# A change to a kernel

A Trainium2 kernel in Tile for eight cores. Each change is traced through the code before it is run; then its result is given, and at the end why.

## The inputs

From the reference program:

~~~python
kernel_name = 'mk_sandwich_d2_jaxref_r8_5852d9'
~~~

The reference program's inputs, by name, type and shape, before any split over the cores:

~~~text
L0_attn_x: bfloat16 [4, 512, 256]
L0_attn_Wq: bfloat16 [256, 2048]
L0_attn_Wk: bfloat16 [256, 2048]
L0_attn_Wv: bfloat16 [256, 2048]
L0_attn_Wo: bfloat16 [2048, 256]
L0_attn_betas: bfloat16 [1, 16, 1, 128]
L0_ffn_router_w: bfloat16 [8, 256]
L0_ffn_w_gate_up: bfloat16 [8, 256, 1024]
L0_ffn_w_down: bfloat16 [8, 512, 256]
L0_ffn_shared_gate_up: bfloat16 [256, 1024]
L0_ffn_shared_down: bfloat16 [512, 256]
L1_attn_Wq: bfloat16 [256, 256]
L1_attn_Wk: bfloat16 [256, 256]
L1_attn_Wv: bfloat16 [256, 256]
L1_attn_Wo: bfloat16 [256, 256]
L1_ffn_weight: bfloat16 [256, 256]
L1_ffn_scale_weight: bfloat16 [256]
L1_ffn_bias: bfloat16 [256]
~~~

## The kernel

This version passes the check below. Parts that the changes do not touch are left out, as marked.

~~~python
import contextlib
import ml_dtypes
import numpy as np
import concourse.bass as bass
import concourse.tile as tile
from concourse import mybir
from concourse.libnrt import PhysicalAddress
from concourse.replica_groups import get_dma_mask_from_physical, logical_to_physical_core_id
F32 = mybir.dt.float32
BF16 = mybir.dt.bfloat16
F16 = mybir.dt.float16
ALU = mybir.AluOpType
ACTF = mybir.ActivationFunctionType
AX = mybir.AxisListType
PSUM = bass.MemoryType.PSUM
NH = 8
EPS = 1e-5
CAP = 64
QSCALE = float(128 ** -0.5)
NEG = -1e30
def input_shard_spec():
    ab = ("core_a", "core_b")
    return {
        "L0_attn_x": (ab, None, None),
        "L0_attn_Wq": (None, "hbm"),
        "L0_attn_Wk": (None, "hbm"),
        "L0_attn_Wv": (None, "hbm"),
        "L0_attn_betas": (None, "hbm", None, None),
    }
def _consts():
# ... lines 31 to 34 left out
    mask8 = np.tile(mask, (1, 8))
# ... lines 36 to 43 left out
    base = np.tile((256 * (col // CAP) + col % CAP)[None, :], (128, 1))
    ch = np.concatenate([ident, base, tri, np.ones((128, 128))], axis=1).astype(np.float16)
    return cb, ch
def kernel(tc: tile.TileContext, ins: dict, outs: list) -> None:
    nc = tc.nc
# ... lines 49 to 53 left out
    with tc.sbuf_pool(name="persist", bufs=1) as P, tc.sbuf_pool(name="small", bufs=4) as S, contextlib.ExitStack() as ORDER, contextlib.ExitStack() as LATE, contextlib.ExitStack() as ATT:
        A = ATT.enter_context(tc.sbuf_pool(name="attn", bufs=1))
        W = ATT.enter_context(tc.sbuf_pool(name="work", bufs=2))
        x_sb = A.tile([128, 4, 256], BF16, name="x_sb")
# ... lines 58 to 60 left out
        ch = P.tile([128, 128 + 512 + 256], F16, name="ch")
        nc.sync.dma_start(out=ch[:], in_=chd[:, :])
        cb = P.tile([128, 128 + 512 + 32 + 384], BF16, name="cb")
# ... lines 64 to 66 left out
        ones16 = ch[:, 768:896]
        identb = cb[:, 0:128]
        maskb = cb[:, 128:640]
        cenb = [cb[:, 800:1056], cb[:, 672:928]]
        indb = cb[:, 640:672].rearrange("p (t j) -> p t j", t=4)
        def ldw(n, shape, src, pool=None, tag=None, bufs=None):
            kw = dict(tag=tag, bufs=bufs) if tag else {}
            w = (pool or P).tile(shape, BF16, name=n, **kw)
            nc.sync.dma_start(out=w[:], in_=src)
            return w
        pk2 = lambda a: a.rearrange("(p k) n -> p k n", k=2)
        big = dict(tag="w4k", bufs=7)
        wk = ldw("wk", [128, 2, 1024], pk2(ins["L0_attn_Wk"]), **big)
        nc.sync.dma_start(out=cb[:], in_=cbd[:, :])
        wq = ldw("wq", [128, 2, 1024], pk2(ins["L0_attn_Wq"]), **big)
        obetab = A.tile([128, 1024], BF16, name="obetab")
# ... lines 83 to 86 left out
        xres = P.tile([128, 2, 256], BF16, name="xres")
# ... lines 88 to 95 left out
        def ldgu(e, pool=None, **kw):
            wgu.append(ldw(f"wgu{e}", [128, 2, 1024], pk2(ins["L0_ffn_w_gate_up"][e]), pool, **kw))
        def lddn(e, pool=None):
            wdn.append(ldw(f"wdn{e}", [128, 4, 256], ins["L0_ffn_w_down"][e].rearrange("(p c) n -> p c n", c=4), pool))
        l1w = []
        for i, n in enumerate(("L1_attn_Wk", "L1_attn_Wv", "L1_attn_Wq", "L1_attn_Wo", "L1_ffn_weight")):
            l1w.append(ldw(f"l1w{i}", [128, 2, 256], ins[n].rearrange("(k p) n -> p k n", p=128)))
        scw = P.tile([128, 2], BF16, name="scw")
        nc.sync.dma_start(out=scw[:], in_=ins["L1_ffn_scale_weight"].rearrange("(k p) -> p k", p=128), allow_slow_non_contiguous=True)
        bias1 = ldw("bias1", [128, 256], ins["L1_ffn_bias"].rearrange("(a n) -> a n", a=1).broadcast_to([128, 256]))
        for e in range(4):
            ldgu(e, **big)
# ... lines 108 to 111 left out
        epst = P.tile([128, 1], F32, name="epst")
        v.memset(epst[:], EPS)
        mhalf = P.tile([128, 1], F32, name="mhalf")
        v.memset(mhalf[:], -0.5)
        dummy = P.tile([128, 1], F32, name="dummy")
        def stats(srcs):
            n = len(srcs)
            mv = S.tile([128, n, 2], F32, tag="mv", name="mv")
            for i, a in enumerate(srcs):
                st = S.tile([128, 6], F32, tag="st", name="st")
                v.bn_stats(st[:], a)
                v.bn_aggr(mv[:, i, :], st[:])
            r = S.tile([128, n], F32, tag="rs", name="rs")
            s.activation(r[:], mv[:, :, 1], ACTF.Abs_reciprocal_sqrt, bias=epst[:])
            return mv, r
        def normalize(dst, src, mv, r, i):
            v.tensor_scalar(dst, src, mv[:, 0:1], r[:, i : i + 1], ALU.subtract, ALU.mult)
        def scale_x(t, x, mean):
            nm = S.tile([128, 1], F32, tag=f"nm{t}", name="nm")
            g.tensor_scalar(nm[:], mean, -2.0 / 256, 0.0, ALU.mult, ALU.add)
            g.tensor_scalar(xsc[:, t, :], x, 2.0 / 256, nm[:], ALU.mult, ALU.add)
        class AddLN:
            def __init__(self, t, op, xin, xout, vin):
                self.t, self.op, self.xin, self.xout, self.vin = t, op, xin[:, t, :], xout[:, t, :], vin
            def one(self, n):
                return S.tile([128, 1], F32, tag=f"{n}{self.t}", name=n)
            def stat_sums(self):
                self.st = S.tile([128, 6], F32, tag="st", name="st")
                v.bn_stats(self.st[:], self.op)
            def stat(self, sums=True):
                if sums:
                    self.stat_sums()
                self.mv = S.tile([128, 2], F32, tag=f"mv{self.t}", name="mv")
                v.bn_aggr(self.mv[:], self.st[:])
                self.r = self.one("r")
                s.activation(self.r[:], self.mv[:, 1:2], ACTF.Abs_reciprocal_sqrt, bias=epst[:])
                self.c, self.mx = self.one("c"), self.one("mx")
                g.tensor_tensor(self.c[:], self.mv[:, 0:1], self.r[:], ALU.mult)
                g.tensor_tensor(self.mx[:], self.c[:], mvx[:, self.t, 0:1], ALU.add)
                self.mx = self.mx[:]
            def cov(self):
                self.c2 = self.one("c2")
                junk = S.tile([128, 256], BF16, tag="lnjunk", bufs=1, name="lnjunk")
                v.scalar_tensor_tensor(junk[:], self.op, 1.0, xsc[:, self.t, :], ALU.mult, ALU.mult, accum_out=self.c2[:])
            def var_w(self):
                self.w = self.one("w")
                v.scalar_tensor_tensor(self.w[:], self.mv[:, 1:2], self.r[:], self.c2[:], ALU.mult, ALU.add)
            def var(self, w=True):
                if w:
                    self.var_w()
                self.v, self.r2 = self.one("v"), self.one("r2")
                v.scalar_tensor_tensor(self.v[:], self.w[:], self.r[:], self.vin, ALU.mult, ALU.add)
                s.activation(self.r2[:], self.v[:], ACTF.Abs_reciprocal_sqrt, bias=epst[:])
            def add(self):
                v.scalar_tensor_tensor(self.xout, self.op, self.r[:], self.xin, ALU.mult, ALU.add)
            def norm(self, xn):
                v.tensor_scalar(xn, self.xout, self.mx, self.r2[:], ALU.subtract, ALU.mult)
            def drop_mean(self, scaled=True):
                if scaled:
                    scale_x(self.t, self.xout, self.mx)
                nc_ = self.one("ncs")
                g.tensor_scalar(nc_[:], self.c[:], -1.0, 0.0, ALU.mult, ALU.add)
                g.tensor_scalar(self.xout, self.xout, 1.0, nc_[:], ALU.mult, ALU.add)
        mvx = P.tile([128, 2, 2], F32, name="mvx")
        xsc = P.tile([128, 2, 256], BF16, name="xsc")
        xnT = P.tile([128, 2, 512], F16, name="xnT")
        attT = P.tile([128, 8, NH, 64], BF16, name="attT")
        x1 = P.tile([128, 2, 256], F32, name="x1")
        xn2 = P.tile([128, 2, 256], F16, name="xn2")
        xn2T = P.tile([128, 2, 256], F16, name="xn2T")
        wkv = P.tile([128, 2, 512], BF16, name="wkv")
        woz = P.tile([128, 2, 512], BF16, name="woz")
        wqT = P.tile([128, 2, 256], BF16, name="wqT")
        wfT = P.tile([128, 2, 256], BF16, name="wfT")
        l1T = [wkv[:, :, 0:256], wkv[:, :, 256:512], wqT[:], woz[:, :, 0:256], wfT[:]]
        tri1 = P.tile([128, 128], F16, name="tri1")
        rwT = P.tile([128, 2, 8], BF16, name="rwT")
        hTs = P.tile([128, 4, 256], BF16, name="hTs")
        xs = P.tile([128, 2, 256], F16, name="xs")
        iota8 = P.tile([128, 8], mybir.dt.uint32, name="iota8")
        p1s = [P.tile([128, 512], F16, name=f"p1{t}") for t in range(2)]
        ohs = P.tile([128, 2, 8], F16, name="ohs")
        slots = [P.tile([128, 1], F32, name=f"slot{t}") for t in range(2)]
        most = P.tile([1, 1], mybir.dt.int32, name="most")
        with (
            tc.tile_pool(name="pp", bufs=4, space=PSUM) as PP,
            tc.tile_pool(name="pm", bufs=1, space=PSUM) as PM,
            tc.tile_pool(name="dr", bufs=1, space=bass.MemoryType.DRAM) as DR,
        ):
            scf = P.tile([128, 2], F32, name="scf")
            g.tensor_copy(scf[:], scw[:])
            rowm = P.tile([128, 2], F32, name="rowm")
            memp = [PM.tile([128, 4, 128], F32, name=f"memp{i}") for i in range(2)]
            def fill(n, tile=None):
                fl = fl0 if tile else PM.tile([128, 512], F32, tag="tp", bufs=2, name="fl")[:]
                for i in range(n):
                    pe.matmul(fl, ident16, iota512, start=True, stop=True, skip_group_check=True)
            fl0 = memp[0][:].rearrange("p a n -> p (a n)")
            ORDER.enter_context(tc.manual_schedule())
            v.memset(xnT[:, 0, :], 1.0)
            for i in range(7):
                pe.matmul(fl0, xnT[:, 0, 0:128], xnT[:, 0, :], start=True, stop=True, skip_group_check=True)
            s.activation(dummy[:], epst[:], ACTF.Abs_reciprocal_sqrt)
            mv4 = S.tile([128, 4, 2], F32, name="mv4", bufs=1)
            r4 = S.tile([128, 4], F32, name="r4", bufs=1)
            pT = A.tile([128, 4, NH, 64], F16, name="pT")
            def ln_stats(t):
                st = S.tile([128, 6], F32, tag="st", name="st")
                v.bn_stats(st[:], x_sb[:, t, :])
                v.bn_aggr(mv4[:, t, :], st[:])
# ... lines 222 to 224 left out
            nm3, ss3 = [S.tile([128, 1], F32, name=n, bufs=1) for n in ("nm3", "ss3")]
            junk3 = W.tile([128, 256], BF16, tag="e1", name="junk3")
# ... lines 227 to 233 left out
            def ln_norm(t):
                xn = W.tile([128, 256], F16, tag="xn", bufs=2, name="xn")
                if t < 3:
                    normalize(xn[:], x_sb[:, t, :], mv4[:, t, :], r4, t)
                else:
                    v.tensor_scalar(xn[:], x_sb[:, t, :], nm3[:], r4[:, t : t + 1], ALU.add, ALU.mult)
                xns.append(xn)
                tp = PM.tile([128, 2, 128], F16, tag="tp", bufs=2, name="tp")
                for k in range(2):
                    pe.transpose(tp[:, k, :], xn[:, k::2], ident16)
                tps.append(tp)
            ln_norm(0)
            for t in range(4):
# ... lines 247 to 252 left out
            qT = A.tile([128, NH, 512], BF16, name="qT")
            kT = A.tile([128, NH, 512], BF16, name="kT")
            sk = A.tile([128, 4, NH, 128], BF16, name="sk")
            sqT = A.tile([128, 4, NH, 128], BF16, name="sqT")
            skT = A.tile([128, 4, NH, 128], BF16, name="skT")
            vb = A.tile([128, 4, 1024], BF16, name="vb")
            vd = A.tile([128, 4, 1024], BF16, name="vd")
            zb = A.tile([128, NH, 8], BF16, name="zb")
            rk = A.tile([128, 4, NH], F32, name="rk")
            nrk = A.tile([128, 4, NH], F32, name="nrk")
            rqb = A.tile([128, 4, NH], BF16, name="rqb")
            rq = A.tile([128, 4, NH], F32, name="rq")
            rqT = A.tile([32, 128], BF16, name="rqT")
            rqd = DR.tile([32, 128], BF16, name="rqd")
            betab = A.tile([128, 1024], BF16, name="betab")
            nident = A.tile([128, 128], BF16, name="nident")
            mems, nsk, nA = [None] * 8, [None] * 4, [None] * 8
            t4 = lambda a: a.rearrange("p (t n) -> p t n", t=4)
            ke = [None] * NH
            def kproj(h):
                ps = PP.tile([128, 512], F32, tag="pp", name="pk")
                for k in range(2):
                    pe.matmul(ps[:], wk[:, k, h * 128 : (h + 1) * 128], xnT[:, k, :], start=(k == 0), stop=(k == 1))
                e = W.tile([128, 512], BF16, tag="e", bufs=3, name="e")
                s.activation(e[:], ps[:], ACTF.Exp)
                e1 = W.tile([128, 512], BF16, tag="e1", name="e1")
                s.activation(kT[:, h, :], ps[:], ACTF.Identity, bias=1.0)
                v.tensor_scalar(e1[:], e[:], 1.0, None, ALU.min)
                ke[h] = e1
            def ksig(h):
                e1 = ke[h]
                v.tensor_tensor(skT[:, :, h, :], t4(e1[:]), t4(kT[:, h, :]), ALU.max)
            def ktrans(h):
                tp = PM.tile([128, 4, 128], BF16, tag="tp", bufs=2, name="tpk")
                for t in range(4):
                    pe.transpose(tp[:, t, :], skT[:, t, h, :], identb)
                v.tensor_copy(sk[:, :, h, :], tp[:])
            qe = [None] * NH
            def qproj(h):
                ps = PP.tile([128, 512], F32, tag="pp", name="pq")
                for k in range(2):
                    pe.matmul(ps[:], wq[:, k, h * 128 : (h + 1) * 128], xnT[:, k, :], start=(k == 0), stop=(k == 1))
                e = W.tile([128, 512], BF16, tag="e", bufs=3, name="eq")
                s.activation(e[:], ps[:], ACTF.Exp)
                (v.tensor_copy if h >= 6 else s.copy)(qT[:, h, :], ps[:])
                q1 = W.tile([128, 512], BF16, tag="q1", bufs=3, name="q1")
                g.tensor_scalar(q1[:], qT[:, h, :], 1.0, 1.0, ALU.mult, ALU.add)
                qe[h] = (e, q1)
            qs1 = [None] * NH
            def qsig_a(h):
                qs1[h] = W.tile([128, 512], BF16, tag="e1", name="eq1")
                v.tensor_scalar(qs1[h][:], qe[h][0][:], 1.0, None, ALU.min)
            def qsig_b(h):
                v.tensor_tensor(sqT[:, :, h, :], t4(qe[h][1][:]), t4(qs1[h][:]), ALU.max)
            def zsums():
                zp = PP.tile([128, NH, 8], F32, tag="pp", name="zp")
                for h in range(NH):
                    for t in range(4):
                        pe.matmul(zp[:, h, :], sk[:, t, h, :], indb[:, t, :], start=(t == 0), stop=(t == 3), skip_group_check=True)
                v.tensor_scalar(zb[:], zp[:], 1.0 / 128, None, ALU.add)
            def denominators(src, dst, dp):
                for t in range(4):
                    for h in range(NH):
                        c0 = t * 64 + h * 8
                        pe.matmul(dp[:, c0 : c0 + 8], src[:, t, h, :], zb[:, h, :], start=True, stop=True, skip_group_check=True)
                for a in range(2):
                    w = dp[a * 64 : a * 64 + 64, a : a + 264].rearrange("p (t x) -> p t x", x=66)[:, :, 0:64]
                    v.reciprocal(dst[a * 64 : a * 64 + 64, :, :], w.rearrange("p t (h j) -> p t h j", j=8)[:, :, :, 0])
            def mk_nsk(t, eng):
                nsk[t] = A.tile([128, NH, 128], BF16, tag="nsk", bufs=3, name="nsk")
                eng.tensor_tensor(nsk[t][:], sk[:, t], nrk[:, t].unsqueeze(2).broadcast_to([128, NH, 128]), ALU.mult)
            vvs = {}
            def vproj_a(t, c):
                cs = slice(c * 512, (c + 1) * 512)
                ps = PP.tile([128, 512], F32, tag="pp", name="pv")
                for k in range(2):
                    pe.matmul(ps[:], xnT[:, k, t * 128 : (t + 1) * 128], wv[:, k, cs], start=(k == 0), stop=(k == 1))
                vv = W.tile([128, 512], BF16, tag="vv", bufs=3, name="vv")
                s.copy(vv[:], ps[:])
                vvs[t, c] = vv
            def vproj_b(t, c, vd_eng=None):
                cs, vv = slice(c * 512, (c + 1) * 512), vvs[t, c]
                v.tensor_tensor(vb[:, t, cs], vv[:], betab[:, cs], ALU.mult)
                (vd_eng or (v if c else g)).tensor_tensor(vd[:, t, cs], vv[:], obetab[:, cs], ALU.mult)
            def mk_nA(t, dve=(), halves=(0, 1), later=None):
                js = [j for j in (2 * t, 2 * t + 1) if 1 <= j <= 6]
                for j in js if 0 in halves else ():
                    nA[j] = A.tile([128, NH, 128], BF16, tag="nA", bufs=5, name="nA")
                for gg in halves:
                    tiles = {j: PP.tile([128, 4, 128], F32, tag="pp", name="aps") for j in js}
                    for hh in range(4):
                        h = gg * 4 + hh
                        for j in js:
                            q0 = (j % 2) * 64
                            pe.matmul(tiles[j][:, hh, :], sk[q0 : q0 + 64, t, h, :], nsk[t][q0 : q0 + 64, h, :], start=True, stop=True, skip_group_check=True)
                    for j in js:
                        args = (v.tensor_copy if j in dve else s.copy, nA[j][:, gg * 4 : gg * 4 + 4, :], tiles[j][:])
                        if later is None:
                            args[0](*args[1:])
                        else:
                            later.append(args)
            def chain_b(j):
                t, q0 = j // 2, (j % 2) * 64
                for h in range(NH):
                    pe.matmul(memp[h // 4][:, h % 4, :], sk[q0 : q0 + 64, t, h, :], vb[q0 : q0 + 64, t, h * 128 : (h + 1) * 128], start=(j == 0 and h % 4 == 0), stop=False, skip_group_check=True)
            def chain_a(j):
                if j > 0:
                    for h in range(NH):
                        pe.matmul(memp[h // 4][:, h % 4, :], nA[j][:, h, :], mems[j][:, h, :], start=False, stop=False, skip_group_check=True)
                mems[j + 1] = A.tile([128, NH, 128], BF16, tag="mem", bufs=7, name="mem")
                s.copy(mems[j + 1][:, 0:4, :], memp[0][:])
                (s.copy if j > 2 else v.tensor_copy)(mems[j + 1][:, 4:8, :], memp[1][:])
            sms = [None] * 4
            def soft_mm(t):
                sc = PP.tile([128, NH, 64], F32, tag="pp", name="sc")
                pe.matmul(sc[:].rearrange("p h n -> p (h n)"), identb, maskb, start=True, stop=False, skip_group_check=True)
                for h in range(NH):
                    for a in range(2):
                        c0 = t * 128 + a * 64
                        pe.matmul(sc[a * 64 : a * 64 + 64, h, :], qT[:, h, c0 : c0 + 64], kT[:, h, c0 : c0 + 64], start=False, stop=(h == NH - 1), skip_group_check=True)
                sms[t] = sc
            mxs = [None] * 4
            def soft_mx(t):
                mxs[t] = S.tile([128, NH], BF16, tag="mx", name="mx")
                v.tensor_reduce(mxs[t][:], sms[t][:], AX.X, ALU.max)
            def soft_sub(t):
                pe.matmul(sms[t][:], nident[:], mxs[t][:].unsqueeze(2).broadcast_to([128, NH, 64]), start=False, stop=True, skip_group_check=True)
            def soft_e(t):
                ex = W.tile([128, NH, 64], F16, tag="d", bufs=3, name="ex")
                s.activation(ex[:], sms[t][:], ACTF.Exp, scale=QSCALE)
                sms[t] = ex
            def soft_b(t):
                ex = sms[t]
                sm = S.tile([128, NH], F32, tag="sm", name="sm")
                v.tensor_reduce(sm[:], ex[:], AX.X, ALU.add)
                rs = S.tile([128, NH], F32, tag="rsm", name="rsm")
                v.reciprocal(rs[:], sm[:])
                pn = W.tile([128, NH, 64], F16, tag="pn", name="pn")
                g.tensor_tensor(pn[:], ex[:], rs[:].unsqueeze(2).broadcast_to([128, NH, 64]), ALU.mult)
                sms[t] = pn
            def soft_c(t, eng):
                pn = sms[t]
                tp = PM.tile([128, NH, 64], F16, tag="tp", bufs=2, name="tpp")
                for h in range(NH):
                    for a in range(2):
                        q0 = a * 64
                        pe.transpose(tp[q0 : q0 + 64, h, :], pn[q0 : q0 + 64, h, :], ident16[q0 : q0 + 64, q0 : q0 + 64])
                eng(pT[:, t], tp[:])
            def rows_out():
                tp = PM.tile([32, 128], BF16, tag="tp", bufs=2, name="rqp")
                pe.transpose(tp[:], rqb[:].rearrange("p t h -> p (t h)"), identb)
                v.tensor_copy(rqT[:], tp[:])
                nc.sync.dma_start(out=rqd[:], in_=rqT[:])
                for a, b in ((0, 1), (1, 2), (2, 4)):
                    src = rqd[8 * a : 8 * b, :].rearrange("h n -> (h n)").rearrange("(a n) -> a n", a=1)
                    nc.sync.dma_start(out=skT[:, a:b].rearrange("p t h n -> p (t h n)"), in_=src.broadcast_to([128, (b - a) * 1024]))
                ldgu(6, **big)
            def qnorm(t, c):
                hs = slice(4 * c, 4 * c + 4)
                v.tensor_tensor(sqT[:, t, hs, :], sqT[:, t, hs, :], skT[:, t, hs, :], ALU.mult)
            def qnorm_first():
                sq = sqT[:, 0, :, 64:128]
                v.tensor_tensor(sq, sq, skT[:, 0, :, 64:128], ALU.mult)
            aps = [None] * 8
            def att_new(j):
                aps[j] = PP.tile([128, NH, 64], F32, tag="pp", name="attp")
            def att_d(j, first=True):
                t, q0 = j // 2, (j % 2) * 64
                if first:
                    att_new(j)
                for h in range(NH):
                    pe.matmul(aps[j][:, h, :], vd[q0 : q0 + 64, t, h * 128 : (h + 1) * 128], pT[q0 : q0 + 64, t, h, :], start=(first and h == 0), stop=(j == 0 or not first), skip_group_check=True)
            def att_m(j, first=False):
                t, q0 = j // 2, (j % 2) * 64
                if first:
                    att_new(j)
                if j > 0:
                    for h in range(NH):
                        pe.matmul(aps[j][:, h, :], mems[j][:, h, :], sqT[:, t, h, q0 : q0 + 64], start=(first and h == 0), stop=not first, skip_group_check=True)
            def att_out(j, eng):
                eng(attT[:, j], aps[j][:])
            def wo_mm(t, op, s0, s1):
                for sp in range(s0, s1):
                    pe.matmul(op, attT[:, t * 4 : t * 4 + 4, :, sp::16], wo[:, sp, :], start=(sp == 0), stop=(sp == 15))
            def res_stats(t):
                st = S.tile([128, 6], F32, tag="st", name="st")
                v.bn_stats(st[:], xres[:, t, :])
                v.bn_aggr(mvx[:, t, :], st[:])
            def tx_ln(t):
                tp = PM.tile([128, 2, 128], F16, tag="tp", bufs=2, name="tpx")
                for k in range(2):
                    pe.transpose(tp[:, k, :], xn2[:, t, k::2], ident16)
                v.tensor_copy(xn2T[:, :, t * 128 : (t + 1) * 128], tp[:])
            m8 = P.tile([128, 2, 8], F32, name="m8")
            def pick(t):
                lp = PM.tile([128, 8], F32, tag="tp", bufs=2, name="lp")
                for k in range(2):
                    pe.matmul(lp[:], xn2T[:, k, t * 128 : (t + 1) * 128], rwT[:, k, :], start=(k == 0), stop=(k == 1))
                idx = S.tile([128, 8], mybir.dt.uint32, tag="idx", name="idx")
                v.max(m8[:, t, :], lp[:])
                v.max_index(idx[:], m8[:, t, :], lp[:])
                v.tensor_tensor(ohs[:, t, :], iota8[:], idx[:, 0:1].broadcast_to([128, 8]), ALU.is_equal)
            def place(t):
                rp = PM.tile([128, 8], F32, tag="tp", bufs=2, name="rp")
                pe.matmul(rp[:], ones16[0:1, :], iota512[0:1, 0:512:64], start=True, stop=False)
                if t == 1:
                    pe.matmul(rp[:], ones16, ohs[:, 0, :], start=False, stop=False)
                pe.matmul(rp[:], tri16, ohs[:, t, :], start=False, stop=True)
                junk = S.tile([128, 8], F32, tag="junk", name="junk")
                v.scalar_tensor_tensor(junk[:], rp[:], 1.0, ohs[:, t, :], ALU.mult, ALU.mult, accum_out=slots[t][:])
            def onehot(t):
                v.tensor_scalar(p1s[t][:], iota512, slots[t][:], None, ALU.is_equal)
            def gate():
                gt = S.tile([128, 2], F32, tag="gt", name="gt")
                s.activation(gt[:], m8[:, :, 0], ACTF.Tanh, scale=0.5)
                g2 = S.tile([128, 2], F32, tag="g2", name="g2")
                g.tensor_scalar(g2[:], gt[:], 0.5, 0.5, ALU.mult, ALU.add)
                s.activation(xs[:, 0, :], xn2[:, 0, :], ACTF.Copy, scale=g2[:, 0:1])
                g.tensor_scalar(xs[:, 1, :], xn2[:, 1, :], g2[:, 1:2], 0.0, ALU.mult, ALU.add)
            def l1prep(i):
                tp = PP.tile([128, 2, 256], BF16, tag="pp", name="tpw")
                for k in range(2):
                    for kk in range(2):
                        pe.transpose(tp[:, kk, k * 128 : (k + 1) * 128], l1w[i][:, k, kk * 128 : (kk + 1) * 128], identb)
                l1ps[i] = tp
            l1ps = {}
            def ffn_prep():
                for k in range(2):
                    junk = S.tile([128, 256], BF16, tag="ljunk", bufs=1, name="ljunk")
                    s.activation(junk[:], l1w[4][:, k, :], ACTF.Copy, scale=-1.0 / 256, accum_out=rowm[:, k : k + 1])
                g.tensor_tensor(rowm[:], rowm[:], scf[:], ALU.mult)
                for k in range(2):
                    g.tensor_scalar(l1w[4][:, k, :], l1w[4][:, k, :], scf[:, k : k + 1], rowm[:, k : k + 1], ALU.mult, ALU.add)
            def ffn_late():
                bm = S.tile([128, 1], F32, tag="bm", name="bm")
                v.tensor_reduce(bm[:], bias1[:], AX.X, ALU.add)
                v.tensor_scalar(bm[:], bm[:], 1.0 / 256, None, ALU.mult)
                v.tensor_scalar(bias1[:], bias1[:], bm[:], None, ALU.subtract)
            def shared_mm(t, c0, ps):
                for c in range(2):
                    for k in range(2):
                        pe.matmul(ps[:, c, t * 128 : (t + 1) * 128], sgu[:, k, c0 + c : c0 // 512 * 512 + 512 : 4], xn2T[:, k, t * 128 : (t + 1) * 128], start=(t == 0 and c == 0 and k == 0), stop=(k == 1), skip_group_check=True)
            def shared_act(c, gp, up, sg):
                s.activation(sg[:], gp[:], ACTF.Silu)
                v.tensor_tensor(hTs[:, c : c + 2, :], up[:], sg[:], ALU.mult)
            if True:
                for c in range(2):
                    bp = PP.tile([128, 512], F32, tag="pp", name="bbp")
                    pe.matmul(bp[:], ones16[0:1, :], beta_row[:, c * 512 : c * 512 + 512], start=True, stop=True)
                    s.activation(betab[:, c * 512 : c * 512 + 512], bp[:], ACTF.Tanh, scale=0.5)
                kproj(0)
                ksig(0)
                kproj(1)
                ksig(1)
                g.tensor_scalar(obetab[:], betab[:], -0.5, 0.5, ALU.mult, ALU.add)
                g.tensor_scalar(betab[:], betab[:], 0.5, 0.5, ALU.mult, ALU.add)
                g.tensor_tensor(tri1[:], tri16, ident16, ALU.add)
                g.tensor_scalar(nident[:], identb, -1.0, 0.0, ALU.mult, ALU.add)
                for h in range(NH):
                    if h + 2 < NH:
                        kproj(h + 2)
                    else:
                        qproj(h + 2 - NH)
                    ktrans(h)
                    if h + 2 < NH:
                        ksig(h + 2)
                qsig_a(0)
                res_stats(0)
                qproj(2)
                zsums()
# ... lines 523 to 528 left out
                denominators(skT, rk, PP.tile([128, 512], F32, tag="pp", name="dp"))
# ... lines 530 to 539 left out
                fill(2)
                chain_b(0)
                chain_a(0)
                vproj_a(1, 0)
                vproj_a(1, 1)
                mk_nA(0)
                qproj(5)
                qsig_b(3)
                vproj_b(1, 0)
                qsig_a(4)
                vproj_b(1, 1)
                chain_b(1)
                chain_a(1)
                qsig_b(4)
                mk_nsk(2, g)
                mk_nA(1, (3,))
                qproj(6)
                qsig_a(5)
                vproj_a(2, 0)
                vproj_b(2, 0)
                qsig_b(5)
                chain_b(2)
                chain_a(2)
                qproj(7)
                mk_nsk(3, g)
                qsig_a(6)
                vproj_a(2, 1)
                vproj_b(2, 1)
                qsig_b(6)
                qsig_a(7)
                chain_b(3)
                chain_a(3)
                soft_mm(0)
                qsig_b(7)
                mk_nA(2, halves=(0,))
                soft_mm(1)
                soft_mx(0)
                soft_mx(1)
                denominators(sqT, rq, PM.tile([128, 512], F32, tag="tp", bufs=2, name="dp"))
                soft_sub(0)
                soft_e(0)
                later = []
                mk_nA(2, halves=(1,), later=later)
                soft_sub(1)
                soft_e(1)
                v.tensor_copy(rqb[:], rq[:])
                for t in range(2):
                    scale_x(t, xres[:, t, :], mvx[:, t, 0:1])
                f, *args = later[0]
                f(*args)
                vproj_a(3, 0)
                f, *args = later[1]
                f(*args)
                rows_out()
                soft_b(0)
                chain_b(4)
                vproj_a(3, 1)
                chain_a(4)
                soft_b(1)
                vproj_b(3, 0)
                vproj_b(3, 1, g)
                soft_mm(2)
                soft_mx(2)
                soft_c(0, v.tensor_copy)
                soft_mm(3)
                soft_mx(3)
                soft_c(1, v.tensor_copy)
                chain_b(5)
                soft_sub(2)
                soft_e(2)
                soft_sub(3)
                soft_e(3)
                chain_a(5)
                soft_b(2)
                mk_nA(3)
                chain_b(6)
                soft_b(3)
                qnorm_first()
                att_d(0)
                att_d(1)
                att_m(0)
                att_out(0, s.copy)
                att_m(1)
                qnorm(1, 0)
                qnorm(1, 1)
                att_out(1, v.tensor_copy)
# ... lines 626 to 639 left out
                att_m(5)
                s.activation(dummy[:], sms[3][:, 0, 0:1], ACTF.Abs_reciprocal_sqrt)
                ops = [memp[t][:, 0:2, :].rearrange("p a n -> p (a n)") for t in range(2)]
                soft_c(3, v.tensor_copy)
# ... lines 644 to 647 left out
                tp = PM.tile([128, 2, 8], BF16, tag="tp", bufs=2, name="tpr")
                for k in range(2):
                    pe.transpose(tp[:, k, :], rw[:, k::2], identb[0:8, 0:8])
                v.tensor_copy(rwT[:], tp[:])
                att_d(6)
# ... lines 653 to 679 left out
                sh = {c0: PP.tile([128, 2, 256], F32, tag="pp", name="sh") for c0 in (0, 512, 2, 514)}
# ... lines 681 to 694 left out
                cp = PM.tile([1, 8], F32, tag="tp", bufs=2, name="cp")
# ... lines 696 to 698 left out
                for c in (0, 2):
                    sgs = W.tile([128, 2, 256], BF16, tag="e", bufs=3, name="sgs")
                    shared_act(c, sh[c], sh[512 + c], sgs)
        ATT.close()
        P = LATE.enter_context(tc.sbuf_pool(name="late", bufs=1, reuse_waits="tile"))
        W = LATE.enter_context(tc.sbuf_pool(name="lwork", bufs=2, reuse_waits="tile"))
# ... lines 705 to 707 left out
        x2 = P.tile([128, 2, 256], F32, name="x2")
        x3 = P.tile([128, 2, 256], F32, name="x3")
        xsT = P.tile([128, 2, 512], F16, name="xsT")
        sT = P.tile([128, 4, 2, 128], F16, name="sT")
        onesb = P.tile([1, 128], BF16, name="onesb")
        ones = P.tile([128, 256], F32, name="ones")
        off = P.tile([128, 2, 9], BF16, name="off")
        yalls = P.tile([128, 2, 256], BF16, name="yalls")
        zs = [P.tile([128, 2, 4, 256], BF16, name=f"z{t}") for t in range(2)]
# ... lines 717 to 719 left out
        with (
            tc.tile_pool(name="p3", bufs=2, space=PSUM, reuse_waits="tile") as P3,
            tc.tile_pool(name="p3s", bufs=1, space=PSUM, reuse_waits="tile") as P3S,
        ):
            fac = P3S.tile([128, 2, 256], F32, name="fac")
            facc = [fac[:, t, :] for t in range(2)]
            def l1center(i):
                tp = P3S.tile([128, 2, 256], F32, tag=("xp", "tph")[i % 2], name="tpc")
                for kk in range(2):
                    for k in range(2):
                        pe.matmul(tp[:, kk, :], l1w[i][:, k, kk * 128 : (kk + 1) * 128], cenb[k], start=(k == 0), stop=(k == 1), skip_group_check=True)
                return tp
            def gather_x(h, eng):
                xp = P3S.tile([128, 2, 256], F32, tag=("xp", "oe")[h], name="xp")
                for t in range(2):
                    for k in range(2):
                        pe.matmul(xp[:, k, :], xs[:, t, k::2], p1s[t][:, h * 256 : h * 256 + 256], start=(t == 0 and k == 0), stop=(t == 1), skip_group_check=True)
                eng(xsT[:, :, h * 256 : h * 256 + 256], xp[:])
            def scatter_T():
                tp = P3S.tile([128, 4, 2, 128], F16, tag="tph", name="sTp")
                for i in range(4):
                    for t in range(2):
                        pe.transpose(tp[:, i, t, :], p1s[t][:, i * 128 : (i + 1) * 128], ident16)
                v.tensor_copy(sT[:], tp[:])
            def shared_down():
                for t in range(2):
                    for c in range(4):
                        pe.matmul(facc[t], hTs[:, c, t * 128 : (t + 1) * 128], sdn[:, c, :], start=(t == 0 and c == 0), stop=False, skip_group_check=True)
            hTe, oes = [None] * 4, [None] * 4
            def gate_up(i):
                gp = P3.tile([128, 4, 128], F32, tag="gp", name="gp")
                up = P3.tile([128, 4, 128], F32, tag="up", name="up")
                for ps, c0 in ((gp, 0), (up, 512)):
                    for c in range(4):
                        for a in range(2):
                            e = 2 * i + a
                            for k in range(2):
                                pe.matmul(ps[:, c, a * 64 : a * 64 + 64], wgu[e][:, k, c0 + c : c0 + 512 : 4], xsT[:, k, e * 64 : e * 64 + 64], start=(k == 0), stop=(k == 1), skip_group_check=True)
                sg = W.tile([128, 4, 128], BF16, tag="sg", name="sg")
                s.activation(sg[:], gp[:], ACTF.Silu)
                hTe[i] = W.tile([128, 4, 128], BF16, tag="hT", bufs=4, name="hT")
                v.tensor_tensor(hTe[i][:], up[:], sg[:], ALU.mult)
            def gate_up_rows(i):
                gp = P3.tile([128, 512], F32, tag="gp", name="gpr")
                up = P3.tile([128, 512], F32, tag="up", name="upr")
                for ps, c0 in ((gp, 0), (up, 512)):
                    for a in range(2):
                        e = 2 * i + a
                        for k in range(2):
                            pe.matmul(ps[a * 64 : a * 64 + 64, :], xsT[:, k, e * 64 : e * 64 + 64], wgu[e][:, k, c0 : c0 + 512], start=(k == 0), stop=(k == 1), skip_group_check=True)
                sg = W.tile([128, 512], BF16, tag="sg", name="sgr")
                s.activation(sg[:], gp[:], ACTF.Silu)
                h = W.tile([128, 512], BF16, tag="hr", bufs=1, name="hr")
                v.tensor_tensor(h[:], up[:], sg[:], ALU.mult)
                tp = P3S.tile([128, 4, 128], BF16, tag="xp", name="hTp")
                for c in range(4):
                    pe.transpose(tp[:, c, :], h[:, c::4], identb)
                hTe[i] = W.tile([128, 4, 128], BF16, tag="hT", bufs=4, name="hT")
                v.tensor_copy(hTe[i][:], tp[:])
            def down(i):
                op = P3S.tile([128, 256], F32, tag=("oe", "tph")[i % 2], name="oe")
                for c in range(4):
                    for a in range(2):
                        pe.matmul(op[a * 64 : a * 64 + 64, :], hTe[i][:, c, a * 64 : a * 64 + 64], wdn[2 * i + a][:, c, :], start=(c == 0), stop=(c == 3), skip_group_check=True)
                oes[i] = W.tile([128, 256], BF16, tag="oeb", bufs=4, name="oeb")
                (v.tensor_copy if i > 1 else s.copy)(oes[i][:], op[:])
            def combine(i):
                for t in range(2):
                    pe.matmul(facc[t], sT[:, i, t, :], oes[i][:], start=False, stop=(i == 3), skip_group_check=True)
            if True:
                for t in range(2):
# ... lines 791 to 826 left out
            xn3 = W.tile([128, 2, 256], F16, name="xn3")
            xn4 = W.tile([128, 2, 256], F16, name="xn4")
            if True:
# ... lines 830 to 832 left out
                for x in b:
                    x.stat(False)
                for i in (4, 3):
                    s.copy(l1T[i], l1center(i)[:])
                fl = P3.tile([128, 512], F32, tag="gp", name="fl")
                for i in range(2):
                    pe.matmul(fl[:], ident16, iota512, start=True, stop=True, skip_group_check=True)
                wz = P3S.tile([128, 2, 256], F32, tag="oe", name="wz")
                for m in range(2):
                    for k in range(2):
                        pe.matmul(wz[:, m, :], l1w[3][:, k, m * 128 : (m + 1) * 128], wfT[:, k, :], start=(k == 0), stop=(k == 1), skip_group_check=True)
                for i in range(4):
                    pe.matmul(fl[:], ident16, iota512, start=True, stop=True, skip_group_check=True)
                for x in b:
                    x.cov()
                for x in b:
                    x.var_w()
                for x in b:
                    x.var(False)
                for x in b:
                    x.add()
# ... lines 854 to 858 left out
        with tc.tile_pool(name="p4", bufs=1, space=PSUM, reuse_waits="tile") as P4:
            xn3T = W.tile([128, 2, 256], F16, name="xn3T")
            ks = W.tile([128, 2, 256], F32, name="ks")
            kv = W.tile([128, 2, 256], BF16, name="kv")
            mine = W.tile([128, 2, 8], F32, name="mine")
            every = W.tile([128, 8, 16], F32, name="every")
            qs = W.tile([128, 2, 256], BF16, name="qs")
            vh0 = W.tile([128, 2, 256], BF16, name="vh0")
            vh1 = W.tile([128, 2, 256], BF16, name="vh1")
            z3s = W.tile([128, 2, 256], F32, name="z3s")
            pkv = [P4.tile([128, 512], F32, tag=f"l1p{i}", name="l1p") for i in range(2)]
            pq = P4.tile([128, 2, 256], F32, name="pq")
            cum = P4.tile([128, 2, 256], F32, name="cum")
            def xT(t, src, dst, eng):
                tp = P4.tile([128, 2, 128], F16, tag="tp", bufs=2, name="tp4")
                for k in range(2):
                    pe.transpose(tp[:, k, :], src[:, t, k * 128 : (k + 1) * 128], ident16)
                eng(dst[:, :, t * 128 : (t + 1) * 128], tp[:])
            def prefix(src, d, first):
                for m in range(2):
                    pe.matmul(cum[:, m, d * 128 : d * 128 + 128], kv[:, src, m * 128 : (m + 1) * 128], tri1[:] if src == d else ones16, start=first and m == 0, stop=(src == d), skip_group_check=True)
            def fill(n):
                fl = P4.tile([128, 512], F32, tag="tp", bufs=2, name="fl")
                for i in range(n):
                    pe.matmul(fl[:], ident16, iota512, start=True, stop=True, skip_group_check=True)
            if True:
                xT(0, xn3, xn3T, s.copy)
# ... lines 886 to 891 left out
                for m in range(2):
                    for k in range(2):
                        pe.matmul(pq[:, m, :], wqT[:, k, m * 128 : (m + 1) * 128], xn3T[:, k, :], start=(k == 0), stop=(k == 1), skip_group_check=True)
                s.activation(qs[:], pq[:], ACTF.Copy, scale=1.0 / 32)
                prefix(0, 0, True)
                prefix(0, 1, False)
                prefix(1, 1, False)
                z3 = P4.tile([128, 2, 256], F32, tag="l1p0", name="z3")
                for t in range(2):
                    for k in range(2):
                        pe.matmul(z3[:, t, :], xn3T[:, k, t * 128 : (t + 1) * 128], wfT[:, k, :], start=(k == 0), stop=(k == 1), skip_group_check=True)
                v.tensor_copy(mine[:], cum[:, :, 31::32])
                with tc.collective(replica_groups=[list(range(8))], shared_outs=[every[:]], sems=1) as cc:
# ... lines 905 to 907 left out
                ir2 = [S.tile([128, 1], F32, tag=f"ir{t}", name="ir2") for t in range(2)]
                op = [P4.tile([128, 256], F32, tag=f"op{t}", name="op") for t in range(2)]
                oz = [P4.tile([128, 256], F32, tag=tag, **kw, name="oz") for tag, kw in (("l1p1", {}), ("tp", dict(bufs=2)))]
                def out_mm(o, vh, c0, w0, first):
                    for m in range(2):
                        pe.matmul(o[:], vh[:, m, c0 : c0 + 128], woz[:, m, w0 : w0 + 256], start=first and m == 0, stop=not first and m == 1)
# ... lines 914 to 923 left out
                for t in range(2):
                    c0, c1 = t * 128, t * 128 + 128
                    v.tensor_tensor(
                        vh1[:, :, c0:c1].rearrange("p m (j r) -> p m j r", r=32),
                        qs[:, :, c0:c1].rearrange("p m (j r) -> p m j r", r=32),
                        off[:, :, bass.ds(vh + t * 4, 4)].unsqueeze(3).broadcast_to([128, 2, 4, 32]),
                        ALU.mult,
                    )
                    out_mm(op[t], vh1, c0, 0, False)
                for t in range(2):
                    out_mm(oz[t], vh1, t * 128, 256, False)
                class Tail:
                    def __init__(self, t):
                        self.t, self.op, self.z = t, op[t][:], oz[t][:]
                        self.u = W.tile([128, 256], F32, tag=f"u{t}", name="u")
                        self.ro = W.tile([128, 256], F32, tag=f"ro{t}", name="ro")
                    def one(self, n):
                        return S.tile([128, 1], F32, tag=f"{n}{self.t}", name=n)
                    def rstd(self, src):
                        ss, r = self.one("ss"), self.one("rr")
                        junk = S.tile([128, 256], BF16, tag="ljunk", bufs=1, name="ljunk")
                        s.activation(junk[:], src, ACTF.Square, scale=1.0 / 16, accum_out=ss[:])
                        s.activation(r[:], ss[:], ACTF.Abs_reciprocal_sqrt, bias=epst[:])
                        return ss, r
                    def stat(self):
                        self.ss, self.r = self.rstd(self.op)
                    def cov(self):
                        self.c2 = self.one("c2")
                        junk = S.tile([128, 256], BF16, tag="lnjunk", bufs=1, name="lnjunk")
                        v.scalar_tensor_tensor(junk[:], self.op, 1.0, xsc[:, self.t, :], ALU.mult, ALU.mult, accum_out=self.c2[:])
                    def var_w(self):
                        self.w = self.one("w")
                        v.scalar_tensor_tensor(self.w[:], self.ss[:], self.r[:], self.c2[:], ALU.mult, ALU.add)
                    def var(self):
                        vv, self.r2 = self.one("v"), self.one("r2")
                        v.scalar_tensor_tensor(vv[:], self.w[:], self.r[:], b[self.t].v[:], ALU.mult, ALU.add)
                        s.activation(self.r2[:], vv[:], ACTF.Abs_reciprocal_sqrt, bias=epst[:])
                    def add(self):
                        s.activation(self.ro[:], self.op, ACTF.Copy, scale=self.r[:])
                        g.tensor_tensor(x3[:, self.t, :], self.ro[:], x2[:, self.t, :], ALU.add)
                    def ffn_u(self):
                        v.scalar_tensor_tensor(self.u[:], self.z, self.r[:], z3s[:, self.t, :], ALU.mult, ALU.add)
                    def ffn(self):
                        v.scalar_tensor_tensor(self.u[:], self.u[:], self.r2[:], bias1[:], ALU.mult, ALU.add)
                    def ffn_stat(self):
                        self.rf = self.rstd(self.u[:])[1]
                    def y(self):
                        v.scalar_tensor_tensor(yalls[:, self.t, :], self.u[:], self.rf[:], x3[:, self.t, :], ALU.mult, ALU.add)
# ... lines 972 to 1009 left out
~~~

## The check

Each version is built for the chip and then run in the instruction-level simulator with its race detector on. The run must end, and the outputs must be finite and agree with the reference within bounds. A version can fail by a data race, a semaphore race, a deadlock, NaN or inf, wrong values, a read of memory that it has not written, or a refusal by the build. The simulator fills memory that was never written with NaN and refuses most reads of bytes that still belong to an earlier tile. Tile gives a tile its slot at its first write; tiles of one tag take their slots in the order in which the code first writes them, while other ready work may be reordered; a deadlock over slots is found when the kernel is built.

## Change 1, to the kernel above

~~~diff
--- before.py
+++ after.py
@@ -334,7 +334,7 @@
                 cs, vv = slice(c * 512, (c + 1) * 512), vvs[t, c]
                 v.tensor_tensor(vb[:, t, cs], vv[:], betab[:, cs], ALU.mult)
                 (vd_eng or (v if c else g)).tensor_tensor(vd[:, t, cs], vv[:], obetab[:, cs], ALU.mult)
-            def mk_nA(t, dve=(), halves=(0, 1), later=None):
+            def mk_nA(t, dve=(), halves=(0, 1), later=None, mms=None):
                 js = [j for j in (2 * t, 2 * t + 1) if 1 <= j <= 6]
                 for j in js if 0 in halves else ():
                     nA[j] = A.tile([128, NH, 128], BF16, tag="nA", bufs=5, name="nA")
@@ -344,16 +344,20 @@
                         h = gg * 4 + hh
                         for j in js:
                             q0 = (j % 2) * 64
-                            pe.matmul(tiles[j][:, hh, :], sk[q0 : q0 + 64, t, h, :], nsk[t][q0 : q0 + 64, h, :], start=True, stop=True, skip_group_check=True)
+                            def mm(o=tiles[j][:, hh, :], a=sk[q0 : q0 + 64, t, h, :], b=nsk[t][q0 : q0 + 64, h, :]):
+                                pe.matmul(o, a, b, start=True, stop=True, skip_group_check=True)
+                            mm() if mms is None else mms.append(mm)
                     for j in js:
                         args = (v.tensor_copy if j in dve else s.copy, nA[j][:, gg * 4 : gg * 4 + 4, :], tiles[j][:])
                         if later is None:
                             args[0](*args[1:])
                         else:
                             later.append(args)
-            def chain_b(j):
+            def chain_b(j, beside=()):
                 t, q0 = j // 2, (j % 2) * 64
                 for h in range(NH):
+                    for f in beside[h * len(beside) // NH : (h + 1) * len(beside) // NH]:
+                        f()
                     pe.matmul(memp[h // 4][:, h % 4, :], sk[q0 : q0 + 64, t, h, :], vb[q0 : q0 + 64, t, h * 128 : (h + 1) * 128], start=(j == 0 and h % 4 == 0), stop=False, skip_group_check=True)
             def chain_a(j):
                 if j > 0:
@@ -363,14 +367,17 @@
                 s.copy(mems[j + 1][:, 0:4, :], memp[0][:])
                 (s.copy if j > 2 else v.tensor_copy)(mems[j + 1][:, 4:8, :], memp[1][:])
             sms = [None] * 4
+            def mask_mm(t, r0):
+                sms[t] = PP.tile([128, NH, 64], F32, tag="pp", name="sc")
+                o = sms[t][:].rearrange("p h n -> p (h n)")
+                two = identb[r0 : r0 + 64, r0 : r0 + 64].unsqueeze(1).broadcast_to([64, 2, 64])
+                return lambda: pe.matmul(o, two, maskb[r0 : r0 + 64, :], start=True, stop=False, skip_group_check=True)
             def soft_mm(t):
-                sc = PP.tile([128, NH, 64], F32, tag="pp", name="sc")
-                pe.matmul(sc[:].rearrange("p h n -> p (h n)"), identb, maskb, start=True, stop=False, skip_group_check=True)
+                sc = sms[t]
                 for h in range(NH):
                     for a in range(2):
                         c0 = t * 128 + a * 64
                         pe.matmul(sc[a * 64 : a * 64 + 64, h, :], qT[:, h, c0 : c0 + 64], kT[:, h, c0 : c0 + 64], start=False, stop=(h == NH - 1), skip_group_check=True)
-                sms[t] = sc
             mxs = [None] * 4
             def soft_mx(t):
                 mxs[t] = S.tile([128, NH], BF16, tag="mx", name="mx")
@@ -567,7 +574,7 @@
                 vproj_b(2, 1)
                 qsig_b(6)
                 qsig_a(7)
-                chain_b(3)
+                chain_b(3, [mask_mm(0, 0), mask_mm(1, 0)])
                 chain_a(3)
                 soft_mm(0)
                 qsig_b(7)
@@ -592,7 +599,7 @@
                 f(*args)
                 rows_out()
                 soft_b(0)
-                chain_b(4)
+                chain_b(4, [mask_mm(2, 64), mask_mm(3, 64)])
                 vproj_a(3, 1)
                 chain_a(4)
                 soft_b(1)
@@ -604,14 +611,17 @@
                 soft_mm(3)
                 soft_mx(3)
                 soft_c(1, v.tensor_copy)
-                chain_b(5)
+                mms, later = [], []
+                mk_nA(3, mms=mms, later=later)
+                chain_b(5, mms)
+                for f, *args in later:
+                    f(*args)
                 soft_sub(2)
                 soft_e(2)
                 soft_sub(3)
                 soft_e(3)
                 chain_a(5)
                 soft_b(2)
-                mk_nA(3)
                 chain_b(6)
                 soft_b(3)
                 qnorm_first()
~~~

### Trace

1. Hunks in order.
- `mk_nA` gains `mms`. Each matmul into an `aps` tile (tag `pp`, 4 banks) becomes a closure `mm`, run at once or appended.
- `chain_b` gains `beside`, closures run between its eight matmuls into `memp`.
- `mask_mm(t, r0)` creates the `sc` tile (tag `pp`), stores it in `sms[t]`, and returns a lambda whose mask matmul has K=64 instead of 128. `soft_mm` now only adds the scores.
- `chain_b(3, ...)` carries the masks of t=0,1 from rows 0:64. `chain_b(4, ...)` carries those of t=2,3 from rows 64:128.
- `mk_nA(3)` moves from after `soft_b(2)` into `chain_b(5, mms)`. Its copies follow before `soft_sub(2)`.

2. Closures. Do the late calls see the right operands? `def mm(o=tiles[j][:, hh, :], a=..., b=...)` binds per iteration through defaults. In `mask_mm`, `o`, `two` and `r0` are locals of one call, so each lambda owns its own. `sms[0..3]` are assigned when the list is built, before any printed use of that index: `soft_mm(0)` and `soft_mm(1)` follow `chain_b(3)`, and `soft_mm(2)` and `soft_mm(3)` follow `chain_b(4)`. The second `later` rebinds a list whose two entries were already called.

3. Slices of `beside`. With length 2, `h * 2 // 8` gives an empty slice for h=0,1,2, entry 0 at h=3, empty for h=4,5,6, and entry 1 at h=7. With length 8 there is one entry per h. For `mk_nA(3)`, `js` is [6], since 7 fails `1 <= j <= 6`. So there are 2 halves × 4 = 8 closures, all run, and the two tiles are filled in the order gg=0 (h=0..3), gg=1 (h=4..7).

4. Operand of the mask matmul. `two` is `identb[r0:r0+64, r0:r0+64]` viewed as [64, 2, 64]: 64 partitions and 128 columns, the middle step being 0. The moving operand is [64, 512] and the output [128, 512] fp32, one 2 KiB bank. Both inputs start at the same partition, 0 or 64. Partitions come from dim 0 only; the zero step is a free-dim step. A stationary operand with several free dims already stands in `attT[:, t * 4 : t * 4 + 4, :, sp::16]`, and zero steps in a moving operand in `soft_sub`. The Trainium skill's fast-weight-load column-step range, -1,023 to 1,024, includes 0. No printed line rejects this form.

5. Values. Output row m equals `maskb[r0 + m % 64]`; before, it was `maskb[m]`. Are they equal? The construction of `mask` is left out. The use decides what it must hold: `sc[a*64 : a*64+64, h, :]` holds the scores of 64-token chunk a against its own 64 keys, for a=0 and a=1 alike, and `mask8` repeats a 64-column mask eight times. The mask within a chunk then depends on m % 64 alone, so either half supplies it. The hidden line cannot be quoted, but the printed layout supports equality.

6. Accumulation bits. The mask matmul keeps `start=True` with all 128 output partitions and all 512 columns. By the PSUM page of the Trainium skill, that clears and sets the bits of the bank in all four quadrants. `soft_mm` and `soft_sub` then add with `start=False`. Between the mask and `soft_mm`, other matmuls write only `memp` or other `pp` banks, so the clear of one bank does not reach the other group.

7. Row tiles. K=64 matmuls on different rows may overlap in the array, and the PSUM page warns that two row tiles must not write one bank at once. `chain_b(3)` has q0=64 beside masks on rows 0:64; `chain_b(4)` has q0=0 beside rows 64:128; `chain_b(5)` has q0=64 beside j=6 with q0=0. The row tiles do differ. The banks differ too: `memp` against live `pp` tiles. Within one `pp` tile the closures share one row tile. The next matmuls into `sc` are `soft_mm`, K=128, occupying every row group, and the K=128 matmuls of `chain_a(3)` or `chain_a(4)` come first. No same-bank pair of distinct half-row tiles is added within one live `pp` tile.

8. Slots, first half. Before `chain_b(3)` the last `pp` tiles are `pq` of `qproj(7)` and `pv` of (2,1); their evacuations are issued earlier. Then come sc0, sc1, and the j=4 and j=5 tiles of half 0: four live. Those last two are copied at once by `s.copy`. Half 1 needs two more tiles before `soft_sub(1)`, while sc1 is still live. Can PE wait for sc1, whose release depends on the later `soft_sub(1)`? That would happen if slots rotated strictly. Slots come from a free pool, however: the slots of j=4 and j=5, and sc0 after `soft_e(0)`, have all their accessors already issued. Two tiles fit without sc1.

9. Slots, second half. At `chain_b(4)` the two half-1 tiles, `pv` of (3,0), sc0 and sc1 all have their last readers issued, so sc2 and sc3 fit. `vproj_a(3, 1)` takes a third and `s.copy` frees it. `chain_b(5)` then needs two `aps` tiles beside live sc2 and sc3: 2 + 2 = 4, exactly `bufs=4`. No tile is first written again until `att_d(0)`, after both `aps` copies and after `soft_e(2)` and `soft_e(3)`. Strict rotation would again tie the second `aps` tile to sc2 and stall; the free pool gives it the slot of `pv` or another that is released.

10. Moved `mk_nA(3)`. Its inputs are `sk[..., 3, ...]` and `nsk[3]`, the latter written by `mk_nsk(3, g)` before `chain_b(3)`. `nA[6]` is the sixth tile of a 5-slot tag; it needs `nA[1]` released, whose reader `chain_a(1)` is long past. Its copies sit on ScalarE before `soft_e(2)` and wait only for closures already issued on PE; those closures wait for no later ScalarE work. `chain_a(5)` still reads `nA[5]` and `mems[5]`, and `nA[6]` is written before any `chain_a(6)`.

11. Neighbours. `mask_mm` reads `identb` and `maskb`, loaded by `nc.sync.dma_start(out=cb[:], ...)`; `identb` is already used in `ktrans`. Tile makes the waits between PE writes and the readers `soft_mx` and `soft_e`; no manual semaphore or wait was removed.

12. Weighing. No certain fault appears. The riskiest new access is the second `aps` tile in `chain_b(5)`, with all four `pp` banks in use; `s.copy(vv[:], ps[:])` of `vproj_a(3, 1)` closes it by freeing the fourth. Next come the zero-step stationary operand and the periodic mask. The forecast is that the version passes, with a slot deadlock as the leading remaining doubt.

Verdict before the run: it passes the check (chance of passing: 81 in 100).

### Result

The version was refused by the build.

~~~text
AssertionError: matmul: the stationary operand (lhsT) lowers to [[1056, 64], [0, 2], [1, 64]], which must be a [K, M] pattern with exactly one free dimension (got 3 dims including the partition dim); slice or rearrange lhsT so its free dims merge (the compiler back end: "RHS AP can only have one free dimension")
~~~

## Trying a fix

The message says that a stationary operand has two free dims, [0, 2] and [1, 64], where one is allowed; [1056, 64] is its partition dim, the row of `cb` being 128 + 512 + 32 + 384 = 1056 elements. The line is `two = identb[...].unsqueeze(1).broadcast_to([64, 2, 64])` in `mask_mm`. A step of 0 cannot merge with 64 unit steps. The slice of `attT` that step 4 cites merges: 4 × 16 = 64 and 8 × 64 = 512 leave one step of 16. `soft_sub` repeats a moving operand. The repair stores both identity copies side by side. Adding the column halves of `identb` does that on all rows. Slice 7 of `attT` stays unused until the last `att_out`, likely j=7, and costs no space. The other changed stationary, a slice of `sk`, has one free dim.

~~~diff
--- before.py
+++ after.py
@@ -371,5 +371,5 @@
                 sms[t] = PP.tile([128, NH, 64], F32, tag="pp", name="sc")
                 o = sms[t][:].rearrange("p h n -> p (h n)")
-                two = identb[r0 : r0 + 64, r0 : r0 + 64].unsqueeze(1).broadcast_to([64, 2, 64])
+                two = attT[r0 : r0 + 64, 7, 0:2, :].rearrange("p a n -> p (a n)")
                 return lambda: pe.matmul(o, two, maskb[r0 : r0 + 64, :], start=True, stop=False, skip_group_check=True)
             def soft_mm(t):
@@ -516,4 +516,5 @@
                 g.tensor_tensor(tri1[:], tri16, ident16, ALU.add)
                 g.tensor_scalar(nident[:], identb, -1.0, 0.0, ALU.mult, ALU.add)
+                g.tensor_tensor(attT[:, 7, 0:2, :], identb[:, 0:64].unsqueeze(1).broadcast_to([128, 2, 64]), identb[:, 64:128].unsqueeze(1).broadcast_to([128, 2, 64]), ALU.add)
                 for h in range(NH):
                     if h + 2 < NH:
~~~

The stored pattern is 128 contiguous columns per row, so the stationary operand has one free dim. Each row holds exactly two ones, at its index modulo 64 and 64 further. The write precedes all four masks, and `att_out` comes after them, so no tile or bank is added. What remains is what the refusal hid: the reordered `pp` slots, where the second half-1 tile must not get the bank of the unfinished `sms[1]`, and the periodicity of the mask. A pass is likelier. Chance of passing: 79 in 100.

The patched version passed the check.

The run confirms that the build accepts the merged operand and that the program's order and values pass with all four half-row masks kept; the patched version was not run on a chip. The patch cures the fault and gives up no part of the change, but `attT` now serves two uses. That `attT[:, 7]` is free until a late `att_out` was a guess at left-out lines, and the pass agrees with it.

## Why change 1 failed

The rule that decides is the build's own: a stationary operand must be a [K, M] pattern with exactly one free dim. It comes from the message. Two free dims that each have a count above 1 merge only if the outer step equals the inner step times the inner count.

Before the change the mask matmul took `identb` whole, 128 unit steps per row, so it met the rule without any merging. In the patched version the repeat is stored in memory, and the 2 × 64 elements of `attT` lie side by side, which merge into 128 unit steps. The zero steps of this repeat now stand only in the inputs of a `g.tensor_tensor`, which the build accepts.

On a chip. The build refuses this version, so no program exists and nothing reaches a chip.

The trace in hindsight. Step 4 went wrong. It found the shape [64, 2, 64] and the zero step, then closed on the `attT` slice of `wo_mm` as a precedent without computing its strides. That slice merges; the broadcast cannot.

Its second precedent, `soft_sub`, concerns the moving operand. The third, the fast-weight-load step range, is a condition for a speed mode and says nothing of how many free dims are legal.

Step 12 ranked the zero-step operand behind the slots. The slot deadlock that it kept as the leading doubt, after steps 8 and 9 had argued against it, did not occur in the patched version, which keeps those slot orders. The same run supports step 5, since the half masks are kept and the values agree.

Step 6 is also wrong in one detail. Between the mask of t=3 and `soft_mm(3)`, the transposes of `soft_c(0)` write a bank of tag `tp`, which is neither `memp` nor a `pp` bank. Its conclusion holds, because that bank is not the one of `sms[3]`.

To carry over. When a change puts a broadcast or multi-dim view in a matmul's stationary operand, write out its step and count pairs and check that the free dims merge into one. A precedent counts only after its own strides are merged and only if it is the same operand.
